# A change to a kernel

A Trainium2 kernel in Tile for eight cores. Each change is traced through the code before it is run; then its result is given, and at the end why.

## The inputs

From the reference program:

~~~python
kernel_name = 'mk_adj_preln_d2_adj_r2_426c06'
_drawn_inputs = setup_float32
def setup_float32(seed: int=0):
    np.random.seed(seed)
    _w = jnp.asarray
    def _rec_inputs():
        import jax
        import jax.numpy as jnp
        _gk = jax.random.key(0)
        x = -0.000929 + 1 * jax.random.normal(jax.random.fold_in(_gk, 1), (8192, 64), jnp.float32)
        _a = jax.random.bernoulli(jax.random.fold_in(_gk, 2), 0.000244141, (8192, 8192))
        _a = jnp.logical_or(_a, jnp.eye(8192, dtype=bool))
        _af = _a.astype(jnp.float32)
        _af = _af * jax.random.uniform(jax.random.fold_in(_gk, 3), (8192, 8192), jnp.float32, 0.05, 1)
        adj = _af
        return (x, adj)
    x, adj = _rec_inputs()
    def _L0_gnn_setup():
        import jax, jax.numpy as jnp
        import numpy as np
        HOP = 2
        N = 8192
        HIDDEN = 64
        key = jax.random.key(0)
        k1, k2, k3 = jax.random.split(key, 3)
        user_embs = jax.random.normal(k1, (N, HIDDEN), dtype=jnp.float32)
        adj = jax.random.uniform(k2, (N, N), dtype=jnp.float32)
        limit = float(np.sqrt(6.0 / (2 * HIDDEN + HIDDEN)))
        W = jax.random.uniform(k3, (HOP, 2 * HIDDEN, HIDDEN), dtype=jnp.float32, minval=-limit, maxval=limit)
        return {'user_embs': user_embs, 'adj': adj, 'W': W}
    _L0_gnn_all = _L0_gnn_setup()
    _L0_gnn_in = {k: v for k, v in _L0_gnn_all.items() if k in ('W',)}
    del _L0_gnn_all
    def _L1_gnn_setup():
        import jax, jax.numpy as jnp
        import numpy as np
        N = 8192
        NFEAT = 64
        NHID = 64
        key = jax.random.key(0)
        k1, k2, k3, k4 = jax.random.split(key, 4)
        x = jax.random.normal(k1, (N, NFEAT), dtype=jnp.float32)
        adj_matrix = jax.random.uniform(k2, (N, N), dtype=jnp.float32)
        degree_norm = jax.random.uniform(k3, (N, 1), dtype=jnp.float32)
        W = jax.random.normal(k4, (NFEAT, NHID), dtype=jnp.float32) / np.sqrt(NFEAT)
        b = jnp.zeros((NHID,), dtype=jnp.float32)
        return {'x': x, 'adj_matrix': adj_matrix, 'degree_norm': degree_norm, 'W': W, 'b': b}
    _L1_gnn_all = _L1_gnn_setup()
    _L1_gnn_in = {k: v for k, v in _L1_gnn_all.items() if k in ('W', 'b')}
    del _L1_gnn_all
    return {'x': x, 'adj': adj, 'L0_gnn_W': _L0_gnn_in['W'], 'L1_gnn_W': _L1_gnn_in['W'], 'L1_gnn_b': _L1_gnn_in['b']}
def setup_float32(seed=0):
    import zlib
    import numpy as np
    out = dict(_drawn_inputs(seed))
    spreads = {'L1_gnn_b': (0.0, 0.1)}
    factors = {}
    for name, (base, spread) in spreads.items():
        noise = np.random.default_rng([zlib.crc32(name.encode()), seed]).standard_normal(out[name].shape)
        drawn = base * np.exp(spread * noise) if base else spread * noise
        out[name] = jnp.asarray(drawn.astype(out[name].dtype))
    for name, factor in factors.items():
        out[name] = (out[name] * factor).astype(out[name].dtype)
    return out
def setup_inputs():
    return {k: jnp.asarray(v).astype(jnp.bfloat16) for k, v in setup_float32(0).items()}
~~~

## The kernel

This version passes the check below.

~~~python
import concourse.bass as bass
import concourse.tile as tile
from concourse import mybir
from concourse.masks import make_identity
BF = mybir.dt.bfloat16
FP = mybir.dt.float32
ALU = mybir.AluOpType
ACT = mybir.ActivationFunctionType
ENG = mybir.EngineType
GROUPS = [list(range(8))]
EPS = 1e-5
ZSCALE = 3.4e38
ZVAL = 1.1283791671
ROUND = 12582912.0
def input_shard_spec():
    return {}
def kernel(tc, ins, outs):
    nc = tc.nc
    x, adj, W0, W1, bias = (ins[k] for k in ("x", "adj", "L0_gnn_W", "L1_gnn_W", "L1_gnn_b"))
    out = outs[0]
    pid_sp = nc.sync.partition_id()
    adj_v = adj[:, :].rearrange("(q i s) (b f) -> s b i q f", i=32, s=64, b=4)
    x_v = x[:, :].rearrange("(p s) f -> p s f", s=64)
    out_v = out[:, :].rearrange("(p r s) f -> p r s f", r=8, s=8)
    with (
        tc.sbuf_pool(name="const", bufs=1) as const,
        tc.sbuf_pool(name="big", bufs=1) as big,
        tc.sbuf_pool(name="work", bufs=2) as work,
        tc.psum_pool(name="hop", bufs=4) as hop,
        tc.psum_pool(name="misc", bufs=2) as misc,
    ):
        Y1 = const.tile([128, 8, 512], BF, name="Y1")
        Y2A = const.tile([128, 8, 256], BF, name="Y2A")
        Y2 = {i: const.tile([128, 8, 64], BF, name="Y2_%d" % i) for i in range(6, 8)}
        Y2B = const.tile([128, 8, 128], BF, name="Y2B")
        stages = [const.tile([128, 2048], BF, name="st_%d" % i) for i in range(6)]
        nst = [0]
        pieces = ((0, 1), (1, 2), (2, 4), (4, 6), (6, 8))
        H3 = [Y1[:].rearrange("p r f -> p (r f)")[:, 512 * a:512 * b].rearrange("p (r f) -> p r f", r=8)
              for a, b in pieces]
        G = [stages[4 + i][:].rearrange("p (r f) -> p r f", r=8) for i in range(2)]
        dests = [Y1[:], Y2A[:], Y2B[:]] + [y[:] for y in Y2.values()] + H3 + G
        xo = const.tile([128, 8, 64], BF, name="xo")
        nc.sync.dma_start(out=xo[:], in_=x_v[:, bass.ds(pid_sp * 8, 8), :])
        wl = const.tile([128, 5, 64], BF, name="wl")
        for hh in range(2):
            sl = slice(64 * hh, 64 * hh + 64)
            nc.gpsimd.dma_start(out=wl[sl, 0:4, :], in_=W0[:, :, :].rearrange("k (u f) m -> f (k u) m", f=64))
            nc.gpsimd.dma_start(out=wl[sl, 4, :], in_=W1[:, :])
        brow = const.tile([1, 2, 64], BF, name="brow")
        for hh in range(2):
            nc.gpsimd.dma_start(out=brow[:, hh, :], in_=bias[None, :])
        ident = const.tile([128, 128], BF, name="ident")
        mhalf = const.tile([128, 8], FP, name="mhalf")
        nc.gpsimd.memset(mhalf[:], -0.5)
        warm = const.tile([128, 2], FP, name="warm")
        nc.scalar.activation(warm[:, 0:1], mhalf[:, 0:1], ACT.Derivative_Erf)
        make_identity(nc, ident[:])
        ones = const.tile([128, 128], BF, name="ones")
        nc.gpsimd.memset(ones[:], 1.0)
        identf = const.tile([128, 128], FP, name="identf")
        make_identity(nc, identf[:])
        selq = const.tile([128, 32], FP, name="selq")
        for b in range(4):
            nc.gpsimd.tensor_copy(selq[32 * b:32 * b + 32, :], identf[32 * b:32 * b + 32, 32 * b:32 * b + 32])
        BD = const.tile([128, 5, 128], BF, name="BD")
        nc.gpsimd.memset(BD[:], 0.0)
        for hh in range(2):
            sl = slice(64 * hh, 64 * hh + 64)
            nc.scalar.copy(BD[sl, 0:5, sl], wl[sl, :, :])
        W0T, WL = BD[:, 0, :], BD[:, 4, :]
        AT = big.tile([128, 8, 32, 256], BF, name="AT")
        AT32 = AT[:].bitcast(FP)
        with (
            tc.collective(replica_groups=GROUPS, shared_outs=dests, sems=15) as cc,
            tc.manual_schedule(engines={ENG.PE, ENG.DVE, ENG.Activation, ENG.Pool}),
        ):
            S_Y1, S_Y2, S_H3, S_G = cc.sems[0], cc.sems[1:5], cc.sems[5:10], cc.sems[10:15]
            def exchange(dst, src, sem):
                inc = cc.remote_dma_broadcast_einops(dst, src, remote_sem=sem, repeat="R p f -> S p R f")
                cc.wait_inc(sem, inc, acquire=[dst])
            def load(s, q):
                st = stages[nst[0] % 6]
                nst[0] += 1
                nc.sync.dma_start(
                    out=st[:], in_=adj_v[bass.ds(pid_sp * 8 + s, 1), :, :, q, :].rearrange("o b i f -> (o b) i f"))
                return st
            dact = const.tile([128, 4, 8], FP, name="dact")
            nc.gpsimd.memset(dact[:], 0.0)
            def transpose(st, s, q):
                nc.vector.transpose(
                    out=AT32[:, (s % 2) * 4 + s // 2, :, 32 * q:32 * q + 32],
                    in_=st[:].bitcast(FP).rearrange("p (j J) -> p J j", J=32),
                )
            dzero = const.tile([128, 4, 8], FP, name="dzero")
            nc.gpsimd.memset(dzero[:], 2048.0 * ZVAL)
            def count_zeros(st, s, q):
                sg = work.tile([128, 2048], BF, tag="sg", name="sg", bufs=3)
                nc.scalar.activation(sg[:], st[:], ACT.Derivative_Erf, scale=ZSCALE, accum_out=dzero[:, q, s:s + 1])
            def count_act(st, s, q):
                sg = work.tile([128, 2048], BF, tag="sg", name="sg", bufs=3)
                nc.scalar.activation(sg[:], st[:], ACT.Sign)
                yield
                nc.scalar.activation(sg[:], sg[:], ACT.Square, accum_out=dact[:, q, s:s + 1])
            def count_dve(st, s, q):
                nc.vector.tensor_scalar(st[:], st[:], 0.0, 0.0, ALU.not_equal, ALU.add, accum_out=dact[:, q, s:s + 1])
            def hop_block(pt, Y, lo, sp, s, start, stop, col=None):
                col = s % 2 if col is None else col
                sl = slice(64 * col, 64 * col + 64)
                for R in range(8):
                    c = 8 * R + sp
                    nc.tensor.matmul(
                        pt[:, sl], AT[:, (s % 2) * 4 + s // 2, c // 2, c % 2::2], Y[:, R, lo:lo + 64],
                        start=start and R == 0, stop=stop and R == 7, skip_group_check=True)
            pre = const.tile([128, 8, 64], FP, name="pre")
            cpad = [const.tile([128, 2, 64], BF, name="cpad_%d" % i) for i in range(2)]
            def ln_stats(src, n, dt):
                st6 = work.tile([128, n, 6], FP, tag="ln6_%d" % n, name="ln6", bufs=4 if n < 8 else 1)
                mv = work.tile([128, n, 2], FP, tag="lnmv_%d" % n, name="lnmv", bufs=4 if n < 8 else 1)
                for i in range(n):
                    nc.vector.bn_stats(st6[:, i, :], src[:, i, :])
                for i in range(n):
                    nc.vector.bn_aggr(mv[:, i, :], st6[:, i, :])
                if n == 8:
                    cen = pre
                elif n == 1:
                    cen = cpad.pop(0)
                else:
                    cen = work.tile([128, n, 64], dt, tag="lnc_%d" % n, name="lnc", bufs=3)
                for i in range(n):
                    nc.vector.tensor_scalar(cen[:, i, :], src[:, i, :], mv[:, i, 0:1], 0.0, ALU.subtract, ALU.max)
                ve = work.tile([128, n], FP, tag="lnve_%d" % n, name="lnve", bufs=4 if n < 8 else 1)
                nc.vector.tensor_scalar(ve[:], mv[:, :, 1], EPS, None, ALU.add)
                rs = work.tile([128, n], FP, tag="lnrs_%d" % n, name="lnrs", bufs=4 if n < 8 else 1)
                nc.gpsimd.tensor_tensor(rs[:], ve[:], mhalf[:, 0:n], ALU.pow)
                return cen, rs
            h0 = const.tile([128, 8, 64], BF, name="h0")
            cen0, rs0 = ln_stats(xo, 8, FP)
            sts = {(0, q): load(0, q) for q in range(4)}
            transpose(sts[0, 0], 0, 0)
            transpose(sts[0, 1], 0, 1)
            for i in range(8):
                nc.vector.tensor_scalar(h0[:, i, :], cen0[:, i, :], rs0[:, i:i + 1], None, ALU.mult)
            h0T = const.tile([128, 4, 128], BF, name="h0T")
            ps = misc.tile([128, 512], BF, tag="m", name="ps_t")
            for t in range(4):
                nc.tensor.transpose(ps[:, t * 128:(t + 1) * 128], h0[:, 2 * t:2 * t + 2, :], ident[:])
            nc.scalar.copy(h0T[:].rearrange("p a b -> p (a b)"), ps[:])
            ps = misc.tile([128, 512], FP, tag="m", name="ps_y")
            for t in range(4):
                nc.tensor.matmul(ps[:, t * 128:(t + 1) * 128], h0T[:, t, :], W0T, start=True, stop=True)
            y1 = const.tile([128, 512], BF, name="y1")
            nc.scalar.copy(y1[:], ps[:])
            exchange(Y1[:], y1[:], S_Y1)
            ps = misc.tile([128, 64], FP, tag="m", name="ps_br")
            nc.tensor.matmul(ps[:], ones[0:1, :], brow[:, 0, :], start=True, stop=True)
            brep = const.tile([128, 64], FP, name="brep")
            nc.scalar.copy(brep[:], ps[:])
            x1 = const.tile([128, 4, 128], BF, name="x1")
            nc.gpsimd.memset(x1[:], 0.0)
            for c in cpad:
                nc.gpsimd.memset(c[:], 0.0)
            x1T = const.tile([128, 4, 128], BF, name="x1T")
            nc.gpsimd.memset(x1T[:], 0.0)
            y2 = const.tile([128, 8, 64], BF, name="y2")
            pt2 = [hop.tile([128, 128], FP, tag="hop", name="hop2") for _ in range(4)]
            h1a = hop.tile([128, 256], FP, tag="h1a", name="h1a", bufs=1)
            h1b = []
            def hop1(s):
                t, half = s // 2, s % 2
                sl = slice(64 * half, 64 * half + 64)
                if s < 4:
                    pt = h1a[:, 64 * s:64 * s + 64]
                elif s < 6:
                    if s == 4:
                        h1b.append(hop.tile([128, 128], FP, tag="hop1", name="h1b", bufs=1))
                    pt = h1b[0][:, 64 * (s - 4):64 * (s - 4) + 64]
                else:
                    pt = hop.tile([128, 64], FP, tag="hop1", name="hop1", bufs=1)[:]
                nc.tensor.matmul(pt, h0T[:, t, :], BD[:, 1, sl], start=s in (0, 4, 6, 7), stop=False,
                                 skip_group_check=True)
                for c in range(64):
                    R, sp = c // 8, c % 8
                    nc.tensor.matmul(
                        pt, AT[:, half * 4 + t, c // 2, c % 2::2], Y1[:, R, 64 * sp:64 * sp + 64],
                        start=False, stop=(c == 63 and s in (3, 5, 6, 7)), skip_group_check=True)
                return pt
            def post_batch(t0, n, src, Y, sem):
                xa = x1[:, t0:t0 + n, :].rearrange("p a b -> p (a b)")
                nc.scalar.activation(xa, src, ACT.Tanh)
                ps = misc.tile([128, 256], BF, tag="m", name="ps_x1")
                for t in range(n):
                    nc.tensor.transpose(ps[:, 128 * t:128 * t + 128], x1[:, t0 + t, :], ident[:])
                yield
                nc.scalar.copy(x1T[:, t0:t0 + n, :].rearrange("p a b -> p (a b)"), ps[:, 0:128 * n])
                ps = misc.tile([128, 256], FP, tag="m", name="ps_y2")
                for t in range(n):
                    nc.tensor.matmul(ps[:, 128 * t:128 * t + 128], x1T[:, t0 + t, :], BD[:, 2, :], start=t == 0,
                                     stop=t == n - 1, skip_group_check=True)
                ya = y2[:, 2 * t0:2 * t0 + 2 * n, :].rearrange("p a b -> p (a b)")
                nc.scalar.copy(ya, ps[:, 0:128 * n])
                exchange(Y[:], ya, sem)
            def post1(s, pt):
                t, half = s // 2, s % 2
                sl = slice(64 * half, 64 * half + 64)
                nc.scalar.activation(x1[:, t, sl], pt, ACT.Tanh)
                ps = misc.tile([128, 128], BF, tag="m", name="ps_x1")
                nc.tensor.transpose(ps[:], x1[:, t, :], ident[:])
                yield
                nc.scalar.copy(x1T[sl, t, :], ps[sl, :])
                ps = misc.tile([128, 64], FP, tag="m", name="ps_y2")
                nc.tensor.matmul(ps[:], x1T[:, t, :], BD[:, 2, sl], start=True, stop=True)
                nc.scalar.copy(y2[:, s, :], ps[:])
                exchange(Y2[s][:], y2[:, s, :], S_Y2[s - 4])
            def hop2(sp, s, stop=False):
                Y, lo = (Y2A, 64 * sp) if sp < 4 else (Y2B, 64 * (sp - 4)) if sp < 6 else (Y2[sp], 0)
                hop_block(pt2[s // 2], Y, lo, sp, s, sp == 0 and s % 2 == 0, stop)
            def residual2(s):
                sl = slice(64 * (s % 2), 64 * (s % 2) + 64)
                nc.tensor.matmul(pt2[s // 2][:, sl], x1T[:, s // 2, :], BD[:, 3, sl], start=False, stop=False,
                                 skip_group_check=True)
            fill = []
            def run(n=99):
                while fill and n > 0:
                    hop2(*fill.pop(0))
                    n -= 1
            late = {
                4: [(sp, s) for s in range(4) for sp in range(4)],
                5: [(sp, s) for s in (4, 5) for sp in range(4)],
                6: [(sp, 6) for sp in range(4)] + [(4, s) for s in range(7)] + [(5, s) for s in range(2)],
            }
            ZEROS = {(s, q) for s in range(4) for q in range(3)} | {(4, 0), (4, 3), (5, 0), (5, 1)}
            squares = []
            COUNTS = {(s, 3) for s in range(4)} | {(4, 1), (4, 2), (5, 2), (5, 3)}
            pend = None
            for s in range(8):
                for q in range(4):
                    if (s, q) not in sts:
                        sts[s, q] = load(s, q)
                    st = sts[s, q]
                    if s > 0 or q >= 2:
                        transpose(st, s, q)
                    if (s, q) == (6, 0):
                        squares += [count_act(st, s, q)]
                        next(squares[0])
                        for z in (1, 2, 3):
                            sts[6, z] = load(6, z)
                        squares += [count_act(sts[6, 1], 6, 1)]
                        next(squares[1])
                    if (s, q) in ZEROS:
                        count_zeros(st, s, q)
                        if (s, q) in ((4, 0), (5, 1)):
                            nc.scalar.activation(warm[:, 1:2], mhalf[:, 0:1], ACT.Tanh)
                    elif (s, q) in COUNTS and (s, q) != (4, 2):
                        count_dve(st, s, q)
                    if (s, q) == (4, 3):
                        count_dve(sts[4, 2], 4, 2)
                    if q == 0 and pend is not None:
                        run(2)
                        next(pend)
                        run(2)
                        next(pend, None)
                        pend = None
                        if squares:
                            next(squares.pop(0), None)
                    if q == 0:
                        run()
                pt = hop1(s)
                if s == 3:
                    pend = post_batch(0, 2, h1a[:], Y2A, S_Y2[0])
                elif s == 5:
                    pend = post_batch(2, 1, h1b[0][:], Y2B, S_Y2[1])
                elif s > 5:
                    pend = post1(s, pt)
                fill += late.get(s, [])
            for q in range(4):
                count_dve(sts[7, q], 7, q)
            hop2(5, 2)
            next(pend)
            hop2(5, 3)
            hop2(5, 4)
            for _ in pend:
                pass
            hop2(5, 5)
            hop2(5, 6)
            for s in range(7):
                hop2(6, s)
            for s in range(8):
                residual2(s)
            hop2(0, 7)
            xn = const.tile([128, 8, 64], FP, name="xn")
            zz = const.tile([128, 8, 64], BF, name="zz")
            base = const.tile([128, 8, 64], FP, name="base")
            x2s = y1[:].rearrange("p (a b) -> p a b", a=8)
            def x2_tanh(a, b):
                c = 64 * (a % 2)
                nc.scalar.activation(x2s[:, a:b, :].rearrange("p a b -> p (a b)"),
                                     pt2[a // 2][:, c:c + 64 * (b - a)], ACT.Tanh)
            def x2_stats(a, b):
                nc.vector.tensor_tensor(xn[:, a:b, :], x2s[:, a:b, :], xo[:, a:b, :], ALU.add)
                return ln_stats(xn[:, a:b, :], b - a, BF)
            def z_block(k, cen, rs):
                a, b = pieces[k]
                n = 64 * (b - a)
                pc = hop.tile([128, 128], BF, tag="hop1", name="ps_c", bufs=1)
                nc.tensor.transpose(pc[:], cen[:].rearrange("p a b -> p (a b)"), ident[:])
                cT = work.tile([128, 128], BF, tag="cT", name="cT")
                nc.scalar.copy(cT[:], pc[:])
                yield
                ps = misc.tile([128, 128], FP, tag="m", name="ps_z")
                nc.tensor.matmul(ps[:, 0:n], cT[:], WL[:, 0:n], start=True, stop=True)
                for z in range(b - a):
                    nc.scalar.mul(zz[:, a + z, :], ps[:, 64 * z:64 * z + 64], rs[:, z:z + 1])
                exchange(H3[k], zz[:, a:b, :].rearrange("p a b -> p (a b)"), S_H3[k])
                yield
                for z in range(b - a):
                    nc.scalar.mul(base[:, a + z, :], ps[:, 64 * z:64 * z + 64], rs[:, z:z + 1])
            pt3 = []
            def hop3(sp, s, stop=False):
                k = next(i for i, (a, b) in enumerate(pieces) if a <= sp < b)
                hop_block(pt3[s % 4], H3[k], 64 * (sp - pieces[k][0]), sp, s, sp == 0 and s < 4, stop, s // 4)
            def hop3_rest(s):
                for sp in range(3, 8):
                    hop3(sp, s, stop=(sp == 7 and s >= 4))
            hop2(7, 0)
            x2_tanh(0, 1)
            for sp in range(1, 5):
                hop2(sp, 7)
            hop2(7, 1, stop=True)
            x2_tanh(1, 2)
            hop2(5, 7)
            z0 = z_block(0, *x2_stats(0, 1))
            next(z0)
            hop2(6, 7)
            hop2(7, 2)
            next(z0)
            hop2(7, 3, stop=True)
            x2_tanh(2, 4)
            z1 = z_block(1, *x2_stats(1, 2))
            hop2(7, 4)
            next(z1)
            hop2(7, 5, stop=True)
            x2_tanh(4, 6)
            next(z0, None)
            next(z1)
            hop2(7, 6)
            hop2(7, 7, stop=True)
            x2_tanh(6, 8)
            z2 = z_block(2, *x2_stats(2, 4))
            next(z2)
            next(z1, None)
            pt3.extend(hop.tile([128, 128], FP, tag="hop", name="hop3") for _ in range(4))
            hop3(0, 0)
            next(z2)
            z3 = z_block(3, *x2_stats(4, 6))
            z4 = z_block(4, *x2_stats(6, 8))
            hop3(0, 1)
            next(z3)
            next(z2, None)
            hop3(0, 2)
            hop3(0, 3)
            next(z3)
            next(z4)
            next(z3, None)
            for s in range(4, 8):
                hop3(0, s)
            hop3(1, 0)
            next(z4)
            next(z4, None)
            for q in range(2, 4):
                count_dve(sts[6, q], 6, q)
            rnd = work.tile([128, 4, 8], FP, tag="rnd", name="rnd", bufs=1)
            nc.vector.tensor_scalar(rnd[:], dzero[:], 1.0 / ZVAL, ROUND, ALU.mult, ALU.add)
            nc.vector.tensor_scalar(rnd[:], rnd[:], -1.0, ROUND + 2048.0, ALU.mult, ALU.add)
            nc.vector.tensor_tensor(dact[:], dact[:], rnd[:], ALU.add)
            nc.vector.tensor_tensor(base[:], base[:], brep[:].unsqueeze(1).to_broadcast([128, 8, 64]), ALU.add)
            for s in range(1, 8):
                hop3(1, s)
            for s in range(7):
                hop3(2, s)
            hop3(2, 7)
            dn = misc.tile([128, 8], FP, tag="m", name="ps_dn")
            for q in range(4):
                nc.tensor.matmul(dn[32 * q:32 * q + 32, :], selq[:], dact[:, q, :],
                                 start=True, stop=True, skip_group_check=True)
            for sp in range(3, 6):
                hop3(sp, 0)
            hop3(6, 0)
            hop3(7, 0)
            dnat = const.tile([128, 8], FP, name="dnat")
            nc.vector.tensor_scalar(dnat[:], dn[:], 1.0, None, ALU.max)
            nc.gpsimd.tensor_tensor(dnat[:], dnat[:], mhalf[:], ALU.pow)
            nc.vector.tensor_scalar(dnat[:], dnat[:], -1.0, None, ALU.mult)
            og = const.tile([128, 8, 64], BF, name="og")
            for t in range(4):
                for s in (2 * t, 2 * t + 1):
                    if s > 0:
                        hop3_rest(s)
                    col = 64 * (s // 4)
                    nc.vector.scalar_tensor_tensor(
                        pre[:, s, :], pt3[s % 4][:, col:col + 64], dnat[:, s:s + 1], base[:, s, :], ALU.mult, ALU.add)
                    nc.vector.scalar_tensor_tensor(og[:, s, :], pre[:, s, :], 0.0, xn[:, s, :], ALU.max, ALU.add)
                    if t == 3:
                        lo = 64 * (s - 4)
                        exchange(G[1][:, :, lo:lo + 64], og[:, s, :], S_G[s - 3])
                if t < 3:
                    exchange(G[t // 2][:, :, 128 * (t % 2):128 * (t % 2) + 128],
                             og[:, 2 * t:2 * t + 2, :].rearrange("p a b -> p (a b)"), S_G[t])
                if t % 2 == 1:
                    nc.sync.dma_start(
                        out=out_v[:, :, 2 * t - 2:2 * t + 2, :].rearrange("p r s f -> p r (s f)"), in_=G[t // 2])
~~~

## The check

Each version is built for the chip and then run in the instruction-level simulator with its race detector on. The run must end, and the outputs must be finite and agree with the reference within bounds. A version can fail by a data race, a semaphore race, a deadlock, NaN or inf, wrong values, a read of memory that it has not written, or a refusal by the build. The simulator fills memory that was never written with NaN and refuses most reads of bytes that still belong to an earlier tile. Tile gives a tile its slot at its first write; tiles of one tag take their slots in the order in which the code first writes them, while other ready work may be reordered; a deadlock over slots is found when the kernel is built.

## Change 1, to the kernel above

~~~diff
--- before.py
+++ after.py
@@ -33,7 +33,7 @@
         Y2A = const.tile([128, 8, 256], BF, name="Y2A")
         Y2 = {i: const.tile([128, 8, 64], BF, name="Y2_%d" % i) for i in range(6, 8)}
         Y2B = const.tile([128, 8, 128], BF, name="Y2B")
-        stages = [const.tile([128, 2048], BF, name="st_%d" % i) for i in range(6)]
+        stages = [const.tile([128, 2048], BF, name="st_%d" % i) for i in range(7)]
         nst = [0]
         pieces = ((0, 1), (1, 2), (2, 4), (4, 6), (6, 8))
         H3 = [Y1[:].rearrange("p r f -> p (r f)")[:, 512 * a:512 * b].rearrange("p (r f) -> p r f", r=8)
@@ -80,7 +80,7 @@
                 inc = cc.remote_dma_broadcast_einops(dst, src, remote_sem=sem, repeat="R p f -> S p R f")
                 cc.wait_inc(sem, inc, acquire=[dst])
             def load(s, q):
-                st = stages[nst[0] % 6]
+                st = stages[nst[0] % 7]
                 nst[0] += 1
                 nc.sync.dma_start(
                     out=st[:], in_=adj_v[bass.ds(pid_sp * 8 + s, 1), :, :, q, :].rearrange("o b i f -> (o b) i f"))
~~~

### Trace

1. The diff, by hunk.
- Hunk 1: `stages` goes from 6 to 7 tiles in `const`, each [128, 2048] BF, 4096 bytes per partition. `G` is still views of `stages[4]` and `stages[5]`.
- Hunk 2: `load` picks `stages[nst[0] % 7]`, so every (s, q) from the seventh load on gets another buffer. No semaphore, PSUM tag or shape changes.

2. Space, since one tile is added near the limit. Constants other than `stages`:
- The Y tiles take 8192+4096+2048+2048 = 16384, and AT takes 131072.
- xo, wl, brow, ident, mhalf, warm, ones, identf, selq and BD take 1024+640+256+256+32+32+256+512+128+1280 = 4416.
- dact, dzero, pre and cpad take 128+128+2048+512 = 2816.
- h0, h0T, y1, x1, x1T, y2, zz and og take 8×1024 = 8192. brep, xn, base and dnat take 256+2048+2048+32 = 4384.

That sums to 167264, and seven stages (28672) make 195936. Work: sg 12288, ln tags 320+512+640, lnc_2 768, cT 512, rnd 128 = 15168. The total is 211104. The Trainium skill's SBUF page gives about 208 KiB usable, about 212,800 bytes. It fits with about 1,700 left; any reservation by the collective itself is not printed.

3. Slot numbering. Loads occur in order n = 4s+q, including the early ones: at (6,0), n = 24, the code calls `sts[6, z] = load(6, z)` for z = 1, 2, 3, giving 25, 26, 27. First trips: n = 0..6 take stages 0..6, and (1,3), n = 7, takes stage 0. Middle: (4,2), n = 18, takes stage 4. Last trips: 24→3, 25→4, 26→5, 27→6, 28→0, 29→1, 30→2, 31→3. With six stages, 26→2, 27→3, 28→4, 29→5, 30→0, 31→1.

4. Does a reload overwrite a tile still needed? `count_dve(sts[4, 2], 4, 2)` is deferred to (4,3). Stage 4 is reloaded by n = 25, which the code writes later, and Tile orders that local reuse. The tiles counted last, (6,2) and (6,3), would be reloaded by n = 33 and 34, which do not exist. Local reuse closes there.

5. Is `G` still disjoint from late local uses? `G = [stages[4 + i][:]...]`. Stage 4's last load is now (6,1). Its readers are `transpose` and the Sign in `count_act`; the following Square reads `sg`, not the stage. The Sign precedes post1's scalar work in ACT's stream, and the transpose feeds hop1(6). Both are upstream of this core's Y2 and H3 sends, so stage 4 closes by data flow.

6. Stage 5 holds (6,2). Its transpose is early, but its count is not: `for q in range(2, 4): count_dve(sts[6, q], 6, q)` stands after `next(z4)` has issued the last H3 exchange. `count_dve` is `nc.vector.tensor_scalar(st[:], st[:], ...)`, so it reads and overwrites stage 5 in place. In the old numbering this tile was stage 2, outside `G`; it now lies in `G[1]`.

7. Who else writes stage 5? Every peer does, by `exchange(G[1][:, :, 0:128], ...)` at t = 2, then two more at t = 3. What must a peer have received from this core first? Its pre for s = 4, 5 needs pt3, which needs all five H3 pieces; this core's last piece leaves after `nc.scalar.mul(zz...)`. It also needs the peer's own dnat, base and xn, all local. The count on this core feeds only its own dact, then its own dnat and og. The G[0] exchanges are awaited through `acquire=[dst]`, whose only printed reader is the output DMA. No chain runs from this core's count to a peer's G[1] send.

8. Could DVE order supply the missing edge? The DVE work behind H3[4] (stats for 6..8) is before the count in program order, so it orders the send's inputs, not the count, before the peer's write. Could a handshake in the broadcast hold the peer back? The call names only `remote_sem=sem`; any ready signal inside it is not printed. The kernel's other reuse, H3 over Y1, is already covered by data flow: a peer's z0 needs Y2[7] from this core, made after hop1(7). No printed line provides such an edge for stage 5.

9. Consequence: a fast peer can write og into stage 5 while this core still counts or rewrites it. In time the peer has many hop3 matmuls to do first, so values may come out right in simulation, but nothing orders the two accesses. Stage 6, holding (6,3), is outside `G` and closes. The counts of (7,q), now in stages 0..3, are harmless.

10. Weighing: space appears to fit, local reuse is ordered, and semaphore counts are unchanged. The fault is `count_dve(sts[6, 2], 6, 2)` against the peers' remote writes into `G[1]`, both in stage 5. The forecast is a data race, with the unseen handshake as the main way it could be spared.

Verdict before the run: it fails with a data race (chance of passing: 13 in 100).

### Result

The version failed with a data race.

~~~text
concourse.bass_interp.WorkerRaceCondition: Worker process crashed during simulation: 1 (exit code 1), 2 (exit code 1), 3 (exit code 1), 4 (exit code 1), 6 (exit code 1), 7 (exit code 1), 8 (exit code 1)
Worker 1 raised bass_rust.RaceCondition: Multi-core race on st_5_121: prior op issued by core 0, current op issued by core 6 (detected on core 0)
WRITE(st_5_121) without proper synchronization with prior op WRITE(st_5_121) which is core 0 DVE instruction #112, but this WRITE is only synchronized with core 0 DVE instructions through #111.
Prior Instruction I-1641 : DVE TensorScalarPtr out=[dt.bfloat16@st_5_121_set:[[2048, 128], [1, 2048]], dt.float32@dact_164_set+22:[[32, 128], [1, 1]]] in=[dt.bfloat16@st_5_121_set:[[2048, 128], [1, 2048]], 0, 0] op0=AluOpType.not_equal reverse0=False op1=AluOpType.add reverse1=False apply_transpose=False is_tensor_scalar_addr=False is_scalar_tensor_tensor=False is_tensor_tensor_scan=False negate_second_output=False  update:S[DVE_88]++1 layer=timed_kernel
Current Instruction I-2035 :  PL RemoteDMABroadcastHostgenTriggerAnt wait:S[DVE_88]>=131 out=[dt.bfloat16@st_5_121_set:[[2048, 128], [256, 8], [1, 128]]] in=[dt.bfloat16@og_1817_set+256:[[512, 128], [1, 128]]] contiguous_bytes=256 remote_sem=113 remote_sem_name=collective_12_88 local_sem_update=SyncUpdate(sync_type='semaphore', id=137, ant_name='DMAHOSTGEN1_88', update_mode='sem-add-imm', update_value=16, update_reg=None) src_stride_d=0 src_stride_i=262144 src_stride_j=0 dst_stride_s=512 dst_stride_i=262144 dst_stride_j=0 dim_i=128 dim_j=1 dst_shared=False cce=0 cce_dtype=0 replica_group_size= [cut]
Prior Instruction Traceback:
File "kernel.py", line 371, in kernel
count_dve(sts[6, q], 6, q)
File "kernel.py", line 106, in count_dve
nc.vector.tensor_scalar(st[:], st[:], 0.0, 0.0, ALU.not_equal, ALU.add, accum_out=dact[:, q, s:s + 1])
~~~

## Trying a fix

Step 6 found it: offset 22 of `dact` is (q, s) = (2, 6), so prior I-1641 is `count_dve(sts[6, 2], 6, 2)` on `st_5_121`; core 6's I-2035 sends `og` from 256 into `G[1]`. `G` must follow the tiles (7,0) and (7,1), now stages 0 and 1.

~~~diff
--- before.py
+++ after.py
@@ -39,5 +39,5 @@
         H3 = [Y1[:].rearrange("p r f -> p (r f)")[:, 512 * a:512 * b].rearrange("p (r f) -> p r f", r=8)
               for a, b in pieces]
-        G = [stages[4 + i][:].rearrange("p (r f) -> p r f", r=8) for i in range(2)]
+        G = [stages[i][:].rearrange("p (r f) -> p r f", r=8) for i in range(2)]
         dests = [Y1[:], Y2A[:], Y2B[:]] + [y[:] for y in Y2.values()] + H3 + G
         xo = const.tile([128, 8, 64], BF, name="xo")
~~~

Loads 28 and 29, tiles (7,0) and (7,1), fill stages 0 and 1, as they filled 4 and 5 under six stages. Their counts precede `x2_stats` in DVE order, hence the H3 sends that a peer needs before any G send. The late counts of (6,2) and (6,3) stay in stages 5 and 6, outside `G`. Space is unchanged and the seven-stage build already reached simulation. The remaining risk is a hidden second race. Chance of passing: 95 in 100.

The patched version passed the check.

The pass confirms that `G` on stages 0 and 1 removes the race with seven stages kept; the patched version was not run on a chip. The patch cures the fault and gives up nothing of the change. "`G` must follow the tiles (7,0) and (7,1)" is too strong: stages 2 and 3 hold (7,2) and (7,3), counted just as early. Counting (6,2) in DVE order before the statistics that feed the last H3 send would be another place, at the cost of its late slot.

## Why change 1 failed

The rule comes from the message: a peer's write must be synchronized with the last local access to the buffer. Before the change `G` lay on buffers whose last counts stood before the first `x2_stats`. The DVE work of those calls feeds the H3 sends, and a peer needs them all before any `G` send.

On a chip the count and the peer's write would be just as unordered; no message shows whether the values would come out wrong.

The trace in hindsight. Steps 6 and 7 decided it. The space sum of step 2, 211104 bytes, leaves about 1,700 of about 212,800; it left a collective reservation open, and both seven-stage versions were simulated, so the space sufficed. Step 8 rested on unprinted code for a possible ready signal; the result settles that no such signal ordered this pair. Step 9's doubt about timing stays open for values, since the failing run stopped at the race. The patched version's pass shows no second fault behind it.

To carry over. When the length of a buffer rotation changes, recompute which load last occupies each buffer that peers later write. Then check that its last local access, in-place writes included, precedes the data that lets those peers send.
